# Reordering the start-up and the tail of a raw-semaphore GAT + residual + LayerNorm kernel: attention-vector load, first adjacency cast, last-batch exponentials, residual adds and norms

A Trainium2 kernel in raw Bass, reviewed for correctness before it was run.

## The reference

~~~python
import numpy as np
import jax
import jax.numpy as jnp
def _softmax(x, axis=-1):
    return jax.nn.softmax(x, axis=axis)
def _gelu(x):
    return jax.nn.gelu(x, approximate=True)
def _silu(x):
    return jax.nn.silu(x)
def _sigmoid(x):
    return jax.nn.sigmoid(x)
def _layernorm(x, axis=-1, eps=1e-5):
    m = jnp.mean(x, axis=axis, keepdims=True)
    v = jnp.var(x, axis=axis, keepdims=True)
    return (x - m) / jnp.sqrt(v + eps)
def _scatter_add(tgt, idx, src, axis=0):
    return tgt.at[idx].add(src)
def _segment_sum(src, seg, n):
    return jax.ops.segment_sum(src, seg, n)
kernel_name = 'mk_adj_resnorm_d1_adj_1024_91686d'
def setup_inputs(seed: int = 0):
    np.random.seed(seed)
    _w = jnp.asarray
    def _rec_inputs():
        import jax
        import jax.numpy as jnp
        _gk = jax.random.key(seed)
        x = -0.0002928 + 1 * jax.random.normal(jax.random.fold_in(_gk, 1), (32, 512, 1024), jnp.float32)
        _a = jax.random.bernoulli(jax.random.fold_in(_gk, 2), 0.03125, (32, 512, 512))
        _a = jnp.logical_or(_a, jnp.swapaxes(_a, -1, -2))
        _a = jnp.logical_or(_a, jnp.eye(512, dtype=bool))
        adj = _a.astype(jnp.int32)
        return x, adj
    x, adj = _rec_inputs()
    def _L0_gnn_setup():
        import jax, jax.numpy as jnp
        import numpy as np
        NEG_INF = -9000000000000000.0
        ALPHA = 0.2
        H, F = (16, 64)
        key = jax.random.key(seed)
        k1, k2, k3, k4, k5 = jax.random.split(key, 5)
        B, N, D = (8, 512, 1024)
        h = jax.random.normal(k1, (B, N, D), dtype=jnp.float32)
        adj = jax.random.randint(k2, (B, N, N), 0, 2, dtype=jnp.int32)
        adj_weight = jax.random.uniform(k3, (B, N, N), dtype=jnp.float32)
        W = jax.random.normal(k4, (1, D, D), dtype=jnp.float32) * (1.414 * (6.0 / (2 * D)) ** 0.5)
        a = jax.random.normal(k5, (1, H, 2 * F, 1), dtype=jnp.float32) * 0.1
        return {'h': h, 'adj': adj, 'adj_weight': adj_weight, 'W': W, 'a': a}
    _L0_gnn_all = _L0_gnn_setup()
    _L0_gnn_in = {k: v for k, v in _L0_gnn_all.items() if k in ('W', 'a', )}
    del _L0_gnn_all
    return {
        "x": x,
        "adj": adj,
        "L0_gnn_W": _L0_gnn_in["W"],
        "L0_gnn_a": _L0_gnn_in["a"],
    }
def reference(x, adj, L0_gnn_W, L0_gnn_a):
    import jax
    import jax.numpy as jnp
    def _L0_gnn_ref(h, adj, adj_weight, W, a):
        import jax, jax.numpy as jnp
        import numpy as np
        NEG_INF = -9000000000000000.0
        ALPHA = 0.2
        H, F = (16, 64)
        B, N, D = h.shape
        Wh = jnp.matmul(h, W)
        Wh = Wh.reshape(B, N, H, F).transpose(0, 2, 1, 3)
        Wh1 = jnp.matmul(Wh, a[:, :, :F, :])
        Wh2 = jnp.matmul(Wh, a[:, :, F:, :])
        e = jax.nn.leaky_relu(Wh1 + Wh2, negative_slope=ALPHA)
        mask = (adj == 0)[:, None, :, :]
        att = jnp.where(mask, NEG_INF, e)
        att = jax.nn.softmax(att, axis=-1)
        att = att * adj_weight[:, None, :, :]
        h_prime = jnp.matmul(att, Wh)
        h_prime = h_prime.transpose(0, 2, 1, 3).reshape(B, N, H * F)
        return jax.nn.elu(h_prime)
    x = _layernorm(x + _L0_gnn_ref(x, adj, adj, L0_gnn_W, L0_gnn_a), axis=-1)
    return x
_drawn_inputs = setup_inputs
def setup_inputs(seed=0):
    import zlib
    import numpy as np
    out = dict(_drawn_inputs(seed))
    spreads = {}
    factors = {}
    for name, (base, spread) in spreads.items():
        noise = np.random.default_rng([zlib.crc32(name.encode()), seed]).standard_normal(out[name].shape)
        drawn = base * np.exp(spread * noise) if base else spread * noise
        out[name] = jnp.asarray(drawn.astype(out[name].dtype))
    for name, factor in factors.items():
        out[name] = (out[name] * factor).astype(out[name].dtype)
    return out
~~~

## The kernel before

This version passed the check below.

~~~python
from contextlib import ExitStack
import concourse.bass as bass
from concourse import mybir
F32 = mybir.dt.float32
F32R = mybir.dt.float32r
BF16 = mybir.dt.bfloat16
I32 = mybir.dt.int32
ALU = mybir.AluOpType
ACT = mybir.ActivationFunctionType
AX = mybir.AxisListType
P = 128
BANK = 512
NEG_INF = -9000000000000000.0
ALPHA = 0.2
EPS = 1e-5
FAR = 1e30
def gat_resnorm(nc: bass.Bass, x, adj, W, a, out):
    B, N, D = x.shape
    H = a.shape[1]
    F = D // H
    T = N // P
    K = D // P
    C = D // BANK
    KC = K // C
    HC = H // C
    U = T * C
    R = 4
    PAIRS = B // 2
    assert (T, C, K, R) == (4, 2, 8, 4) and B % 2 == 0 and B >= 6
    with ExitStack() as ctx:
        def sb(name, shape, dt):
            return ctx.enter_context(nc.sbuf_tensor(name, shape, dt))
        def ps(name, shape, dt):
            return ctx.enter_context(nc.psum_tensor(name, shape, dt))
        def sem(name):
            return ctx.enter_context(nc.semaphore(name))
        w_hi = sb("w_hi", [P, K, D], F32R)
        w_lo = sb("w_lo", [P, K, D], F32R)
        x_sb = sb("x_sb", [P, 2, T, D], F32)
        xT_hi = sb("xT_hi", [P, 2, K, P], F32R)
        xT_lo = sb("xT_lo", [P, 2, K, P], F32R)
        wh_hi = sb("wh_hi", [P, T, D], F32R)
        wh_lo = sb("wh_lo", [P, T, D], F32R)
        adj_int = sb("adj_int", [P, T, N], I32)
        adj_r = sb("adj_r", [P, 2, N], F32R)
        adjT = sb("adjT", [P, T, T, P], F32R)
        v_sb = sb("v_sb", [P, T, D], F32)
        p_sb = sb("p_sb", [P, 2, D], F32)
        prod = sb("prod", [P, D], F32)
        a_sum = sb("a_sum", [P, H, F], F32)
        seen = sb("seen", [P, N], BF16)
        ident = sb("ident", [P, P], F32)
        ident_r = sb("ident_r", [P, P], F32R)
        zero = sb("zero", [P, 1], F32)
        eps = sb("eps", [P, 1], F32)
        minus_half = sb("minus_half", [P, 1], F32)
        e_row = sb("e_row", [P, T, H], F32)
        deg = sb("deg", [P, T], F32)
        masked = sb("masked", [P, T], F32)
        e_cap = sb("e_cap", [P, T], F32)
        n_low = sb("n_low", [P, T], F32)
        n_score = sb("n_score", [P, T], F32)
        e_act = sb("e_act", [P, T, H], F32)
        e_top = sb("e_top", [P, T, H], F32)
        row_max = sb("row_max", [P, T, H], F32)
        shifted = sb("shifted", [P, 2, T, H], F32)
        powers = sb("powers", [P, 2, T, H], F32)
        z_part = sb("z_part", [P, 2, T, H], F32)
        z_sum = sb("z_sum", [P, T, H], F32)
        z_inv = sb("z_inv", [P, T, H], F32)
        coef = sb("coef", [P, T, H], F32)
        stats = sb("stats", [P, T, C, 6], F32)
        mean_var = sb("mean_var", [P, T, 2], F32)
        var_eps = sb("var_eps", [P, T], F32)
        rstd = sb("rstd", [P, T], F32)
        mean_rstd = sb("mean_rstd", [P, T], F32)
        shift = sb("shift", [P, T], F32)
        units = ps("units", [P, R, BANK], F32)
        xT_ps = ps("xT_ps", [P, C, KC * P], F32)
        adjT_ps = ps("adjT_ps", [P, 2, T * P], F32)
        w_in = [[sem(f"w_in{c}_{k}") for k in range(K)] for c in range(C)]
        a_in = sem("a_in")
        x_in = [[sem(f"x_in{s}_{t}") for t in range(T)] for s in range(2)]
        y_out = [[sem(f"y_out{s}_{t}") for t in range(T)] for s in range(2)]
        adj_in = [sem(f"adj_in{t}") for t in range(T)]
        ident_zero = sem("ident_zero")
        consts = sem("consts")
        ident_r_done = sem("ident_r_done")
        adj_float = sem("adj_float")
        w_hi_done = sem("w_hi_done")
        w_lo_done = sem("w_lo_done")
        a_sum_done = sem("a_sum_done")
        xT_turned = sem("xT_turned")
        adj_turned = sem("adj_turned")
        wh_summed = sem("wh_summed")
        agg_summed = sem("agg_summed")
        xT_hi_done = sem("xT_hi_done")
        xT_lo_done = sem("xT_lo_done")
        adjT_done = sem("adjT_done")
        wh_hi_done = sem("wh_hi_done")
        wh_lo_done = sem("wh_lo_done")
        prod_done = sem("prod_done")
        e_done = sem("e_done")
        deg_done = sem("deg_done")
        step_done = sem("step_done")
        shifted_done = sem("shifted_done")
        powers_done = sem("powers_done")
        coef_done = sem("coef_done")
        v_done = sem("v_done")
        exp_done = sem("exp_done")
        neg_done = sem("neg_done")
        elu_done = sem("elu_done")
        res_done = sem("res_done")
        last_res_done = sem("last_res_done")
        stats_done = sem("stats_done")
        mean_var_done = sem("mean_var_done")
        eps_done = sem("eps_done")
        rstd_done = sem("rstd_done")
        mean_rstd_done = sem("mean_rstd_done")
        shift_done = sem("shift_done")
        normed = sem("normed")
        x_rows = x.rearrange("b (t p) d -> b t p d", p=P)
        out_rows = out.rearrange("b (t p) d -> b t p d", p=P)
        adj_rows = adj.rearrange("b (t p) n -> b t p n", p=P)
        w_rows = W.rearrange("a (k p) n -> (a k) p n", p=P)
        a_row = a.rearrange("a h (two f) c -> (a c) h two f", two=2)
        def cols(c):
            return slice(c * BANK, (c + 1) * BANK)
        def w_stage(k, c):
            return v_sb[:, k, cols(c)] if k < T else x_sb[:, 1, k - T, cols(c)]
        def batches(engine, batch):
            batch(0, 0, 0, True)
            batch(0, 1, 1, True)
            with engine.Fori(1, PAIRS - 1) as q:
                batch(q, 0, 2, True)
                batch(q, 1, 2, True)
            batch(PAIRS - 1, 0, 2, True)
            batch(PAIRS - 1, 1, 2, False)
        block = ctx.enter_context(nc.Block())
        @block.sync
        def _(sp):
            def load_x(q, s, t):
                sp.dma_start(x_sb[:, s, t, :], x_rows[2 * q + s, t]).then_inc(x_in[s][t], 16)
            def load_adj(q, s, t):
                sp.dma_start(adj_int[:, t, :], adj_rows[2 * q + s, t]).then_inc(adj_in[t], 16)
            def store_y(q, s, t):
                sp.wait_ge(normed, 8 * q + 4 * s + t + 1)
                sp.dma_start(out_rows[2 * q + s, t], x_sb[:, s, t, :]).then_inc(y_out[s][t], 16)
            def batch(q, s, before, more):
                qn, sn = (q, 1) if s == 0 else (q + 1, 0)
                qp = q if s == 1 else q - 1
                for t in range(T):
                    if more:
                        sp.wait_ge(adj_float, 8 * q + 4 * s + t + 1)
                        load_adj(qn, sn, t)
                    if before > 0:
                        store_y(qp, 1 - s, t)
                    if more:
                        if before == 0:
                            sp.wait_ge(w_lo_done, K + T + t + 1)
                        else:
                            sp.wait_ge(y_out[1 - s][t], 16 * (qp + 1))
                        load_x(qn, sn, t)
            load_x(0, 0, 0)
            for c in range(C):
                for k in range(K):
                    sp.dma_start(w_stage(k, c), w_rows[k][:, cols(c)]).then_inc(w_in[c][k], 16)
                if c == 0:
                    load_adj(0, 0, 0)
                    load_x(0, 0, 1)
                    sp.dma_start(p_sb[:, :, :].rearrange("p s d -> p (s d)"),
                                 a_row.rearrange("a h two f -> a (h two f)").partition_broadcast(P)
                                 ).then_inc(a_in, 16)
            for t in range(1, T):
                load_adj(0, 0, t)
                if t > 1:
                    load_x(0, 0, t)
            batches(sp, batch)
            for t in range(T):
                store_y(PAIRS - 1, 1, t)
            for s in range(2):
                for t in range(T):
                    sp.wait_ge(y_out[s][t], 16 * PAIRS)
        @block.gpsimd
        def _(pool):
            pool.memset(ident[:, :], 0.0).then_inc(ident_zero, 1)
            pool.memset(zero[:, :], 0.0).then_inc(consts, 1)
            pool.memset(eps[:, :], EPS).then_inc(consts, 1)
            pool.memset(minus_half[:, :], -0.5).then_inc(consts, 1)
            pool.wait_ge(ident_zero, 1)
            pool.affine_select(out=ident[:, :], in_=ident[:, :], compare_op=ALU.not_equal, fill=1.0,
                               base=0, pattern=[[-1, P]], channel_multiplier=1).then_inc(consts, 1)
            pool.wait_ge(consts, 4)
            def residual(q, s, t):
                n = 8 * q + 4 * s + t
                pool.wait_ge(elu_done, n + 1)
                pool.wait_ge(x_in[s][t], 16 * (q + 1))
                pool.tensor_tensor(x_sb[:, s, t, :], p_sb[:, t % 2, :], x_sb[:, s, t, :],
                                   ALU.add).then_inc(res_done, 1)
            def norm_factors(q, s, t):
                n = 8 * q + 4 * s + t
                pool.wait_ge(mean_var_done, n + 1)
                pool.tensor_tensor(var_eps[:, t:t + 1], mean_var[:, t, 1:2], eps[:, :],
                                   ALU.add).then_inc(eps_done, 1)
                pool.wait_ge(eps_done, n + 1)
                pool.tensor_tensor(rstd[:, t:t + 1], var_eps[:, t:t + 1], minus_half[:, :],
                                   ALU.pow).then_inc(rstd_done, 1)
                pool.wait_ge(rstd_done, n + 1)
                pool.tensor_tensor(mean_rstd[:, t:t + 1], mean_var[:, t, 0:1], rstd[:, t:t + 1],
                                   ALU.mult).then_inc(mean_rstd_done, 1)
                pool.wait_ge(mean_rstd_done, n + 1)
                pool.tensor_tensor(shift[:, t:t + 1], zero[:, :], mean_rstd[:, t:t + 1],
                                   ALU.subtract).then_inc(shift_done, 1)
            def batch(q, s, before, more):
                qp = q if s == 1 else q - 1
                if before > 0:
                    for t in range(T):
                        residual(qp, 1 - s, t)
                        norm_factors(qp, 1 - s, t)
            batches(pool, batch)
            residual(PAIRS - 1, 1, 0)
            for t in range(T):
                if t + 1 < T - 1:
                    residual(PAIRS - 1, 1, t + 1)
                norm_factors(PAIRS - 1, 1, t)
        @block.tensor
        def _(pe):
            def turn_x(q, s, t, before):
                n = 8 * q + 4 * s + t
                pe.wait_ge(x_in[s][t], 16 * (q + 1))
                for c in range(C):
                    if before > 0 or t > 0:
                        pe.wait_ge(xT_lo_done, 2 * n - 2 + c + 1)
                    for k in range(KC):
                        mm = pe.transpose(xT_ps[:, c, k * P:(k + 1) * P],
                                          x_sb[:, s, t, (KC * c + k) * P:(KC * c + k + 1) * P], ident[:, :])
                    mm.then_inc(xT_turned, 1)
            def turn_adj(q, s, t, before):
                n = 8 * q + 4 * s + t
                pe.wait_ge(adj_float, n + 1)
                if before > 0 or t > 1:
                    pe.wait_ge(adjT_done, n - 1)
                for j in range(T):
                    mm = pe.matmul(adjT_ps[:, t % 2, j * P:(j + 1) * P], adj_r[:, t % 2, j * P:(j + 1) * P],
                                   ident_r[:, :], start=True, stop=True)
                mm.then_inc(adj_turned, 1)
            def wh_unit(q, s, t, c, before):
                n = 8 * q + 4 * s + t
                u = C * t + c
                bank = units[:, u % R, :]
                if u >= R:
                    pe.wait_ge(prod_done, 16 * q + 8 * s + u - R + 1)
                elif before > 0:
                    pe.wait_ge(v_done, 16 * q + 8 * s - R + u + 1)
                if c == 0:
                    pe.wait_ge(xT_lo_done, 2 * n + 2)
                for k in range(K):
                    if before == 0 and u < C:
                        pe.wait_ge(w_lo_done, K * c + k + 1)
                    passes = [(xT_hi, w_hi), (xT_hi, w_lo), (xT_lo, w_hi)]
                    for i, (xs, ws) in enumerate(passes):
                        mm = pe.matmul(bank, xs[:, t % 2, k, :], ws[:, k, cols(c)],
                                       start=(k == 0 and i == 0), stop=(k == K - 1 and i == 2))
                mm.then_inc(wh_summed, 1)
            def agg_unit(q, s, t, c):
                a_unit = C * t + c
                bank = units[:, a_unit % R, :]
                if a_unit < R:
                    pe.wait_ge(prod_done, 16 * q + 8 * s + R + a_unit + 1)
                else:
                    pe.wait_ge(v_done, 16 * q + 8 * s + a_unit - R + 1)
                pe.wait_ge(adjT_done, 8 * q + 4 * s + t + 1)
                for j in range(T):
                    if t == 0:
                        pe.wait_ge(wh_lo_done, 16 * q + 8 * s + C * j + c + 1)
                    for i, wh in enumerate((wh_hi, wh_lo)):
                        mm = pe.matmul(bank, adjT[:, t, j, :], wh[:, j, cols(c)],
                                       start=(j == 0 and i == 0), stop=(j == T - 1 and i == 1))
                mm.then_inc(agg_summed, 1)
            def batch(q, s, before, more):
                for t in range(T):
                    wh_unit(q, s, t, 0, before)
                    if t < T - 1:
                        turn_x(q, s, t + 1, before)
                    turn_adj(q, s, t, before)
                    wh_unit(q, s, t, 1, before)
                if more:
                    qn, sn = (q, 1) if s == 0 else (q + 1, 0)
                    turn_x(qn, sn, 0, 1)
                for t in range(T):
                    for c in range(C):
                        agg_unit(q, s, t, c)
            pe.wait_ge(consts, 4)
            pe.wait_ge(ident_r_done, 1)
            turn_x(0, 0, 0, 0)
            batches(pe, batch)
        @block.scalar
        def _(act):
            def split_x(q, s, t):
                n = 8 * q + 4 * s + t
                for c in range(C):
                    act.wait_ge(xT_turned, 2 * n + c + 1)
                    act.activation(xT_hi[:, t % 2, KC * c:KC * (c + 1), :],
                                   xT_ps[:, c, :].rearrange("p (k i) -> p k i", i=P),
                                   ACT.Identity).then_inc(xT_hi_done, 1)
            def adj_to_float(q, s, t, before):
                n = 8 * q + 4 * s + t
                act.wait_ge(adj_in[t], 16 * (2 * q + s + 1))
                if before > 0 or t > 1:
                    act.wait_ge(adj_turned, n - 1)
                    act.wait_ge(deg_done, n - 1)
                act.activation(adj_r[:, t % 2, :], adj_int[:, t, :], ACT.Identity).then_inc(adj_float, 1)
            def keep_adj(q, s, t):
                act.wait_ge(adj_turned, 8 * q + 4 * s + t + 1)
                act.activation(adjT[:, t, :, :], adjT_ps[:, t % 2, :].rearrange("p (j i) -> p j i", i=P),
                               ACT.Identity).then_inc(adjT_done, 1)
            def split_wh(q, s, t, c):
                u = C * t + c
                act.wait_ge(wh_summed, 16 * q + 8 * s + u + 1)
                act.activation(wh_hi[:, t, cols(c)], units[:, u % R, :], ACT.Identity).then_inc(wh_hi_done, 1)
            def exp_v(q, s, t, before):
                n = 8 * q + 4 * s + t
                act.wait_ge(v_done, 16 * q + 8 * s + 2 * t + 2)
                if before > 1 or t > 1:
                    act.wait_ge(res_done, n - 1)
                act.activation(p_sb[:, t % 2, :], v_sb[:, t, :], ACT.Exp).then_inc(exp_done, 1)
            def norm(q, s, t):
                act.wait_ge(shift_done, 8 * q + 4 * s + t + 1)
                act.activation(x_sb[:, s, t, :], x_sb[:, s, t, :], ACT.Identity,
                               bias=shift[:, t:t + 1], scale=rstd[:, t:t + 1]).then_inc(normed, 1)
            def batch(q, s, before, more):
                qp = q if s == 1 else q - 1
                for t in range(T):
                    adj_to_float(q, s, t, before)
                    split_wh(q, s, t, 0)
                    if before > 0:
                        exp_v(qp, 1 - s, t, before)
                    if t < T - 1:
                        split_x(q, s, t + 1)
                    keep_adj(q, s, t)
                    if before > 0 and t > 0:
                        norm(qp, 1 - s, t - 1)
                    split_wh(q, s, t, 1)
                if more:
                    qn, sn = (q, 1) if s == 0 else (q + 1, 0)
                    split_x(qn, sn, 0)
                act.wait_ge(shifted_done, 4 * q + 2 * s + 2)
                act.activation(powers[:, :, :, :], shifted[:, :, :, :], ACT.Exp).then_inc(powers_done, 1)
                if before > 0:
                    norm(qp, 1 - s, T - 1)
            act.wait_ge(consts, 4)
            act.activation(ident_r[:, :], ident[:, :], ACT.Identity).then_inc(ident_r_done, 1)
            split_x(0, 0, 0)
            for c in range(C):
                for k in range(K):
                    act.wait_ge(w_in[c][k], 16)
                    act.activation(w_hi[:, k, cols(c)], w_stage(k, c), ACT.Identity).then_inc(w_hi_done, 1)
            batches(act, batch)
            for t in range(T):
                exp_v(PAIRS - 1, 1, t, 2)
                if t > 0:
                    norm(PAIRS - 1, 1, t - 1)
            norm(PAIRS - 1, 1, T - 1)
        @block.vector
        def _(dve):
            def split_x(q, s, t):
                n = 8 * q + 4 * s + t
                for c in range(C):
                    dve.wait_ge(xT_hi_done, 2 * n + c + 1)
                    dve.tensor_tensor(xT_lo[:, t % 2, KC * c:KC * (c + 1), :],
                                      xT_ps[:, c, :].rearrange("p (k i) -> p k i", i=P),
                                      xT_hi[:, t % 2, KC * c:KC * (c + 1), :].bitcast(F32),
                                      ALU.subtract).then_inc(xT_lo_done, 1)
            def split_wh(q, s, t, c, before):
                u = C * t + c
                n_u = 16 * q + 8 * s + u
                dve.wait_ge(wh_hi_done, n_u + 1)
                dve.tensor_tensor(wh_lo[:, t, cols(c)], units[:, u % R, :], wh_hi[:, t, cols(c)].bitcast(F32),
                                  ALU.subtract).then_inc(wh_lo_done, 1)
                if before > 0 or t > 0:
                    dve.wait_ge(e_done, n_u - 1)
                dve.tensor_tensor(prod[:, cols(c)].rearrange("p (h f) -> p h f", f=F),
                                  units[:, u % R, :].rearrange("p (h f) -> p h f", f=F),
                                  a_sum[:, HC * c:HC * (c + 1), :], ALU.mult).then_inc(prod_done, 1)
            def score(q, s, t, c):
                dve.wait_ge(prod_done, 16 * q + 8 * s + 2 * t + c + 1)
                dve.tensor_reduce(e_row[:, t, HC * c:HC * (c + 1)],
                                  prod[:, cols(c)].rearrange("p (h f) -> p h f", f=F),
                                  AX.X, ALU.add).then_inc(e_done, 1)
            def count(q, s, t, before):
                dve.wait_ge(adj_float, 8 * q + 4 * s + t + 1)
                if before > 0 or t > 0:
                    dve.wait_ge(deg_done, 8 * q + 4 * s + t)
                dve.tensor_scalar(seen[:, :], adj_r[:, t % 2, :].bitcast(F32), 0.0, None, ALU.not_equal, ALU.add,
                                  accum_out=deg[:, t:t + 1]).then_inc(deg_done, 1)
            STEPS = 11
            def rows(m):
                return m[:, :].unsqueeze(2).to_broadcast([P, T, H])
            def row_bounds(q, s):
                base = STEPS * (2 * q + s)
                dve.wait_ge(deg_done, 8 * q + 4 * s + T)
                dve.tensor_scalar(masked[:, :], deg[:, :], -1.0, float(N), ALU.mult, ALU.add
                                  ).then_inc(step_done, 1)
                dve.tensor_scalar(e_cap[:, :], deg[:, :], FAR, NEG_INF, ALU.mult, ALU.add
                                  ).then_inc(step_done, 1)
                dve.wait_ge(step_done, base + 1)
                dve.tensor_scalar(n_low[:, :], masked[:, :], FAR, -FAR, ALU.mult, ALU.add
                                  ).then_inc(step_done, 1)
                dve.wait_ge(step_done, base + 3)
                dve.tensor_scalar(n_score[:, :], n_low[:, :], NEG_INF, None, ALU.min).then_inc(step_done, 1)
            def coefs(q, s, before):
                b = 2 * q + s
                base = STEPS * b
                dve.wait_ge(e_done, U * b + U)
                dve.scalar_tensor_tensor(out=e_act[:, :, :], in0=e_row[:, :, :], scalar=ALPHA,
                                         in1=e_row[:, :, :], op0=ALU.mult, op1=ALU.max).then_inc(step_done, 1)
                dve.wait_ge(step_done, base + 5)
                dve.tensor_tensor(e_top[:, :, :], e_act[:, :, :], rows(e_cap), ALU.min).then_inc(step_done, 1)
                dve.wait_ge(step_done, base + 6)
                dve.tensor_tensor(row_max[:, :, :], e_top[:, :, :], rows(n_score), ALU.max
                                  ).then_inc(step_done, 1)
                dve.wait_ge(step_done, base + 7)
                dve.tensor_tensor(shifted[:, 0, :, :], e_top[:, :, :], row_max[:, :, :], ALU.subtract
                                  ).then_inc(shifted_done, 1)
                dve.tensor_tensor(shifted[:, 1, :, :], rows(n_score), row_max[:, :, :], ALU.subtract
                                  ).then_inc(shifted_done, 1)
                dve.wait_ge(powers_done, b + 1)
                dve.tensor_tensor(z_part[:, 0, :, :], powers[:, 0, :, :], rows(deg), ALU.mult
                                  ).then_inc(step_done, 1)
                dve.tensor_tensor(z_part[:, 1, :, :], powers[:, 1, :, :], rows(masked), ALU.mult
                                  ).then_inc(step_done, 1)
                dve.wait_ge(step_done, base + 9)
                dve.tensor_tensor(z_sum[:, :, :], z_part[:, 0, :, :], z_part[:, 1, :, :], ALU.add
                                  ).then_inc(step_done, 1)
                dve.wait_ge(step_done, base + 10)
                dve.reciprocal(z_inv[:, :, :], z_sum[:, :, :]).then_inc(step_done, 1)
                dve.wait_ge(step_done, base + 11)
                if before > 0:
                    dve.wait_ge(v_done, 16 * q + 8 * s)
                dve.tensor_tensor(coef[:, :, :], powers[:, 0, :, :], z_inv[:, :, :], ALU.mult
                                  ).then_inc(coef_done, 1)
            def scale(q, s, t, c, before):
                a_unit = C * t + c
                dve.wait_ge(agg_summed, 16 * q + 8 * s + a_unit + 1)
                if a_unit == 0:
                    dve.wait_ge(coef_done, 2 * q + s + 1)
                if c == 0 and before > 0:
                    dve.wait_ge(elu_done, 8 * q + 4 * s + t - T + 1)
                dve.tensor_tensor(v_sb[:, t, cols(c)].rearrange("p (h f) -> p h f", f=F),
                                  units[:, a_unit % R, :].rearrange("p (h f) -> p h f", f=F),
                                  coef[:, t, HC * c:HC * (c + 1)].unsqueeze(2).to_broadcast([P, HC, F]),
                                  ALU.mult).then_inc(v_done, 1)
            def elu(q, s, t):
                n = 8 * q + 4 * s + t
                dve.wait_ge(exp_done, n + 1)
                dve.tensor_scalar(p_sb[:, t % 2, :], p_sb[:, t % 2, :], 1.0, -1.0, ALU.min, ALU.add
                                  ).then_inc(neg_done, 1)
                dve.wait_ge(neg_done, n + 1)
                dve.tensor_tensor(p_sb[:, t % 2, :], v_sb[:, t, :], p_sb[:, t % 2, :], ALU.max
                                  ).then_inc(elu_done, 1)
            def half_stats(q, s, t, before):
                n = 8 * q + 4 * s + t
                dve.wait_ge(res_done, n + 1)
                if before > 1:
                    dve.wait_ge(mean_var_done, n - T + 1)
                for c in range(C):
                    dve.bn_stats(stats[:, t, c, :], x_sb[:, s, t, cols(c)]).then_inc(stats_done, 1)
            def wait_for_stats(q, s, t, before):
                n = 8 * q + 4 * s + t
                dve.wait_ge(stats_done, 2 * n + 2)
                if before > 1:
                    dve.wait_ge(shift_done, n - T + 1)
            def row_stats(t):
                dve.bn_aggr(mean_var[:, t, :], stats[:, t, :, :].rearrange("p c s -> p (c s)")
                            ).then_inc(mean_var_done, 1)
            def batch(q, s, before, more):
                qp = q if s == 1 else q - 1
                for t in range(T):
                    split_wh(q, s, t, 0, before)
                    score(q, s, t, 0)
                    if t < T - 1:
                        split_x(q, s, t + 1)
                    count(q, s, t, before)
                    if before > 0:
                        elu(qp, 1 - s, t)
                    if t == T - 1:
                        row_bounds(q, s)
                    split_wh(q, s, t, 1, before)
                    if before > 0 and t < T - 1:
                        half_stats(qp, 1 - s, t, before)
                        wait_for_stats(qp, 1 - s, t, before)
                    score(q, s, t, 1)
                    if before > 0 and t < T - 1:
                        row_stats(t)
                coefs(q, s, before)
                scale(q, s, 0, 0, before)
                scale(q, s, 0, 1, before)
                if before > 0:
                    half_stats(qp, 1 - s, T - 1, before)
                    wait_for_stats(qp, 1 - s, T - 1, before)
                scale(q, s, 1, 0, before)
                if before > 0:
                    row_stats(T - 1)
                scale(q, s, 1, 1, before)
                if more:
                    qn, sn = (q, 1) if s == 0 else (q + 1, 0)
                    split_x(qn, sn, 0)
                else:
                    elu(q, s, 0)
                scale(q, s, 2, 0, before)
                scale(q, s, 2, 1, before)
                if not more:
                    elu(q, s, 1)
                scale(q, s, 3, 0, before)
                scale(q, s, 3, 1, before)
            def finish(q, s, t):
                half_stats(q, s, t, 2)
                wait_for_stats(q, s, t, 2)
                row_stats(t)
            split_x(0, 0, 0)
            for c in range(C):
                for k in range(K):
                    dve.wait_ge(w_hi_done, K * c + k + 1)
                    dve.tensor_tensor(w_lo[:, k, cols(c)], w_stage(k, c), w_hi[:, k, cols(c)].bitcast(F32),
                                      ALU.subtract).then_inc(w_lo_done, 1)
                if c == 0:
                    dve.wait_ge(a_in, 16)
                    a_two = p_sb[:, :, :].rearrange("p s d -> p (s d)").rearrange(
                        "p (h two f) -> p h two f", h=H, two=2)
                    dve.tensor_tensor(a_sum[:, :, :], a_two[:, :, 0, :], a_two[:, :, 1, :], ALU.add
                                      ).then_inc(a_sum_done, 1)
            dve.wait_ge(a_sum_done, 1)
            batches(dve, batch)
            last = (PAIRS - 1, 1)
            finish(*last, 0)
            elu(*last, 2)
            finish(*last, 1)
            elu(*last, 3)
            dve.wait_ge(elu_done, T * B)
            dve.tensor_tensor(x_sb[:, 1, T - 1, :], p_sb[:, (T - 1) % 2, :], x_sb[:, 1, T - 1, :], ALU.add
                              ).then_inc(last_res_done, 1)
            finish(*last, 2)
            dve.wait_ge(last_res_done, 1)
            for c in range(C):
                dve.bn_stats(stats[:, T - 1, c, :], x_sb[:, 1, T - 1, cols(c)]).then_inc(stats_done, 1)
            wait_for_stats(*last, T - 1, 2)
            row_stats(T - 1)
def kernel(x, adj, L0_gnn_W, L0_gnn_a):
    import numpy as np
    import concourse.bacc as bacc
    from concourse.bass_utils import run_bass_kernel_spmd
    nc = bacc.Bacc("TRN2", target_bir_lowering=False, num_devices=1)
    arrays = {"x": x, "adj": adj, "W": L0_gnn_W, "a": L0_gnn_a}
    arrays = {f"in_{k}": np.ascontiguousarray(v) for k, v in arrays.items()}
    args = [nc.dram_tensor(k, v.shape, mybir.dt.from_np(v.dtype), kind="ExternalInput").ap()
            for k, v in arrays.items()]
    out = nc.dram_tensor("out", arrays["in_x"].shape, F32, kind="ExternalOutput").ap()
    gat_resnorm(nc, *args, out)
    r = run_bass_kernel_spmd(nc, [arrays], core_ids=[0])
    return r.results[0]["out"]
~~~

## The change

The change shortens the ends of the pipeline, where there is no neighbouring batch to overlap with. At the start, the load and sum of `a` move behind all of the weight pieces, and the first adjacency tile is cast between the two weight halves. At the end, the Scalar engine runs the first exponential of the last batch as soon as its powers are done, then the other three, and only then the norms. The last two residual adds move from GpSimd to the Vector engine, so GpSimd keeps only residuals 0 and 1 and the norm factors.

~~~diff
--- before.py
+++ after.py
@@ -167,11 +167,11 @@
                     sp.dma_start(w_stage(k, c), w_rows[k][:, cols(c)]).then_inc(w_in[c][k], 16)
                 if c == 0:
                     load_adj(0, 0, 0)
                     load_x(0, 0, 1)
-                    sp.dma_start(p_sb[:, :, :].rearrange("p s d -> p (s d)"),
-                                 a_row.rearrange("a h two f -> a (h two f)").partition_broadcast(P)
-                                 ).then_inc(a_in, 16)
+            sp.dma_start(p_sb[:, :, :].rearrange("p s d -> p (s d)"),
+                         a_row.rearrange("a h two f -> a (h two f)").partition_broadcast(P)
+                         ).then_inc(a_in, 16)
             for t in range(1, T):
                 load_adj(0, 0, t)
                 if t > 1:
                     load_x(0, 0, t)
@@ -218,11 +218,10 @@
                         residual(qp, 1 - s, t)
                         norm_factors(qp, 1 - s, t)
             batches(pool, batch)
             residual(PAIRS - 1, 1, 0)
+            residual(PAIRS - 1, 1, 1)
             for t in range(T):
-                if t + 1 < T - 1:
-                    residual(PAIRS - 1, 1, t + 1)
                 norm_factors(PAIRS - 1, 1, t)
         @block.tensor
         def _(pe):
             def turn_x(q, s, t, before):
@@ -330,9 +329,10 @@
                                bias=shift[:, t:t + 1], scale=rstd[:, t:t + 1]).then_inc(normed, 1)
             def batch(q, s, before, more):
                 qp = q if s == 1 else q - 1
                 for t in range(T):
-                    adj_to_float(q, s, t, before)
+                    if before > 0 or t > 0:
+                        adj_to_float(q, s, t, before)
                     split_wh(q, s, t, 0)
                     if before > 0:
                         exp_v(qp, 1 - s, t, before)
                     if t < T - 1:
@@ -345,8 +345,10 @@
                     qn, sn = (q, 1) if s == 0 else (q + 1, 0)
                     split_x(qn, sn, 0)
                 act.wait_ge(shifted_done, 4 * q + 2 * s + 2)
                 act.activation(powers[:, :, :, :], shifted[:, :, :, :], ACT.Exp).then_inc(powers_done, 1)
+                if not more:
+                    exp_v(q, s, 0, before)
                 if before > 0:
                     norm(qp, 1 - s, T - 1)
             act.wait_ge(consts, 4)
             act.activation(ident_r[:, :], ident[:, :], ACT.Identity).then_inc(ident_r_done, 1)
@@ -354,14 +356,15 @@
             for c in range(C):
                 for k in range(K):
                     act.wait_ge(w_in[c][k], 16)
                     act.activation(w_hi[:, k, cols(c)], w_stage(k, c), ACT.Identity).then_inc(w_hi_done, 1)
+                if c == 0:
+                    adj_to_float(0, 0, 0, 0)
             batches(act, batch)
+            for t in range(1, T):
+                exp_v(PAIRS - 1, 1, t, 2)
             for t in range(T):
-                exp_v(PAIRS - 1, 1, t, 2)
-                if t > 0:
-                    norm(PAIRS - 1, 1, t - 1)
-            norm(PAIRS - 1, 1, T - 1)
+                norm(PAIRS - 1, 1, t)
         @block.vector
         def _(dve):
             def split_x(q, s, t):
                 n = 8 * q + 4 * s + t
@@ -512,40 +515,43 @@
                 if not more:
                     elu(q, s, 1)
                 scale(q, s, 3, 0, before)
                 scale(q, s, 3, 1, before)
-            def finish(q, s, t):
-                half_stats(q, s, t, 2)
+            def last_residual(q, s, t):
+                dve.wait_ge(elu_done, 8 * q + 4 * s + t + 1)
+                dve.tensor_tensor(x_sb[:, s, t, :], p_sb[:, t % 2, :], x_sb[:, s, t, :], ALU.add
+                                  ).then_inc(last_res_done, 1)
+            def last_stats(q, s, t):
+                if t < 2:
+                    half_stats(q, s, t, 2)
+                else:
+                    dve.wait_ge(last_res_done, t - 1)
+                    for c in range(C):
+                        dve.bn_stats(stats[:, t, c, :], x_sb[:, s, t, cols(c)]).then_inc(stats_done, 1)
                 wait_for_stats(q, s, t, 2)
                 row_stats(t)
             split_x(0, 0, 0)
             for c in range(C):
                 for k in range(K):
                     dve.wait_ge(w_hi_done, K * c + k + 1)
                     dve.tensor_tensor(w_lo[:, k, cols(c)], w_stage(k, c), w_hi[:, k, cols(c)].bitcast(F32),
                                       ALU.subtract).then_inc(w_lo_done, 1)
-                if c == 0:
-                    dve.wait_ge(a_in, 16)
-                    a_two = p_sb[:, :, :].rearrange("p s d -> p (s d)").rearrange(
-                        "p (h two f) -> p h two f", h=H, two=2)
-                    dve.tensor_tensor(a_sum[:, :, :], a_two[:, :, 0, :], a_two[:, :, 1, :], ALU.add
-                                      ).then_inc(a_sum_done, 1)
+            dve.wait_ge(a_in, 16)
+            a_two = p_sb[:, :, :].rearrange("p s d -> p (s d)").rearrange(
+                "p (h two f) -> p h two f", h=H, two=2)
+            dve.tensor_tensor(a_sum[:, :, :], a_two[:, :, 0, :], a_two[:, :, 1, :], ALU.add
+                              ).then_inc(a_sum_done, 1)
             dve.wait_ge(a_sum_done, 1)
             batches(dve, batch)
             last = (PAIRS - 1, 1)
-            finish(*last, 0)
+            last_stats(*last, 0)
             elu(*last, 2)
-            finish(*last, 1)
+            last_residual(*last, 2)
+            last_stats(*last, 1)
             elu(*last, 3)
-            dve.wait_ge(elu_done, T * B)
-            dve.tensor_tensor(x_sb[:, 1, T - 1, :], p_sb[:, (T - 1) % 2, :], x_sb[:, 1, T - 1, :], ALU.add
-                              ).then_inc(last_res_done, 1)
-            finish(*last, 2)
-            dve.wait_ge(last_res_done, 1)
-            for c in range(C):
-                dve.bn_stats(stats[:, T - 1, c, :], x_sb[:, 1, T - 1, cols(c)]).then_inc(stats_done, 1)
-            wait_for_stats(*last, T - 1, 2)
-            row_stats(T - 1)
+            last_residual(*last, 3)
+            last_stats(*last, 2)
+            last_stats(*last, 3)
 def kernel(x, adj, L0_gnn_W, L0_gnn_a):
     import numpy as np
     import concourse.bacc as bacc
     from concourse.bass_utils import run_bass_kernel_spmd
~~~

## The check

The check is the build for the chip, then a run in the instruction-level simulator with its race detector on. The run must end, and the outputs must be finite and agree with the reference within bounds. The ways it can end:

A. it passes
B. a data race: two accesses to the same memory (SBUF, PSUM or DRAM) that nothing orders, a PSUM bank conflict among them
C. a semaphore race: a wait that different increments can meet, or an increment or clear that is not ordered with a wait and can change what the wait sees
D. deadlock or hang: instructions wait on each other for ever, whether the build finds the cycle, the simulator stops, or the run times out
E. NaN or inf turns up in an output or on the way
F. wrong values: finite, but they differ from the reference by more than the check allows
G. a read of memory that was never written or still holds another tile's data, or an access out of bounds
H. the build refuses the kernel: no space, an operand or instruction that the hardware rules do not allow, or a check of the builder such as low-precision accumulation
I. the chip stops the program with an error

## The review, before the run

Write base = 8(PAIRS-1)+4 for the first row tile of the last batch.

**Start-up.**
- The `a` load into `p_sb` now follows every weight load. SP waits on nothing before it, so `dve.wait_ge(a_in, 16)` is met. `a_sum` is first read in `split_wh`, after `dve.wait_ge(a_sum_done, 1)`.
- The first overwrite of `p_sb` is `exp_v` in batch (0,1). It waits for `v_done` 2, which DVE posts after its `a_sum_done` wait. Safe.
- `adj_to_float(0, 0, 0, 0)` runs once before the batches, and `if before > 0 or t > 0` drops the old call, so `adj_float` still counts one per tile. It needs `adj_in[0]`, whose DMA is queued after the c=0 pieces with no wait ahead of it. The reload of `adj_int[:, 0]` still waits for `adj_float` 1.

**Counts in the tail.**
- `exp_done`: tile 0 inside the last batch, then `range(1, T)`. That is four increments in order with no duplicate.
- `res_done`: GpSimd ends at base+2. The largest waits are base+2, in `exp_v` for t=3 and `half_stats` for t=1. Nothing waits for base+3.
- `last_res_done`: two DVE increments. `dve.wait_ge(last_res_done, t - 1)` asks for 1 and 2. The wait for 1 comes with both issued, but they complete in order on one engine, as `step_done` base+1 already does.
- `stats_done` still gains two per tile in order 0 to 3, and `normed` keeps its order.

**Deadlock.**
- `exp_v` for t=0 needs `v_done` from `scale` (0,0) and (0,1), plus `res_done` base-1. DVE posts the former after `powers_done`, which ACT has already issued.
- `norm(prev, 3)` needs `row_stats(T - 1)`, which DVE issues before it waits in `elu(q, s, 0)`.
- `exp_v` 1 needs `v_done` 4 and `res_done` base. `exp_v` 2 and 3 need GpSimd residuals 0 and 1, which need only `elu` 0 and 1 from the DVE batch.
- GpSimd now issues both residuals before `norm_factors`, so ACT can delay every last norm without blocking an exponential. No cycle.

**Buffer reuse.**
- `p_sb[:, 0]`: residual 0, then `exp_v` 2 through `res_done` base+1, then `elu`, then `last_residual`, which waits for `elu_done` base+3. `p_sb[:, 1]` is the same with base+2 and base+4.
- `rstd` and `shift`: `exp_v` 0 now precedes `norm(prev, 3)`, so the old argument needs rechecking. Columns 0 to 2 were read by norms inside the t loop, before `exp_v` 0. Column 3 is rewritten only after `mean_var_done` base+4, which depends on `exp_v` 3, after `norm(prev, 3)` on ACT.
- `stats[:, 2]` and `stats[:, 3]` skip the explicit `mean_var_done` wait. DVE has already seen `res_done` base+1, posted after GpSimd's `norm_factors(prev, 3)` waited for `mean_var_done` base. That covers both.
- `mean_var` keeps its `shift_done` wait in `wait_for_stats`.

**Least trusted place.** `last_residual` for t=2 updates `x_sb[:, 1, 2, :]` on DVE without the `x_in` wait that GpSimd's `residual` had. The order is transitive: PE waits for `x_in` in `turn_x`, both halves post `xT_turned`, ACT posts `xT_hi_done`, and DVE waits for it in `split_x`. This orders DVE after the DMA write and after PE's reads. The earlier version relied on the same chain for t=3. ACT's norm reads the result through `mean_var_done` and `shift_done`.

**Shapes, numerics, build.** Operands, dtypes and arithmetic are unchanged. The moved adds are fp32 SBUF operands starting at partition 0. No PSUM access or bank assignment changes.

A 90%, B 4%, C 2%, D 2%, E 0.3%, F 1%, G 0.3%, H 0.3%, I 0.1%.

Forecast: A

## The result

The version passed the check.

## Which parts matter

Each of these was run through the same check:

- the change without its part at lines 171 to 173 (from `sp.dma_start(p_sb[:, :, :].rearrange("p s d -> p (s d)"),`) of the kernel before: passed the check

## Why

Write base = 8(PAIRS-1)+4 for tile 0 of the last batch. The version passed, and each moved piece keeps an order that the code spells out.

**Attention vector.** Nothing else touches `p_sb` until the first `exp_v`, in batch (0,1). That call waits for `v_done` 2, which DVE can post only after `dve.wait_ge(a_sum_done, 1)`. The sum itself stands behind `dve.wait_ge(a_in, 16)`, and SP issues the load with no wait before it. The run without the part at lines 171 to 173 also passed, so correctness does not depend on which of these two places the load is queued in.

**First adjacency cast.** `adj_to_float(0, 0, 0, 0)` is matched by the guard `if before > 0 or t > 0:`, so `adj_float` still rises once per tile. Without the guard, tile 0 would be cast twice. Every later `adj_float` wait could then be met one cast early, and `adj_r` could be rewritten while PE or DVE read it (not run).

**Exponentials of the last batch.** `exp_v(q, s, 0, before)` gives tile 0 and `for t in range(1, T):` gives the other three, so `exp_done` counts four. Leaving `range(T)` would have run tile 0 twice and put `exp_done` one ahead of the data (not run).

**Slot reuse in `p_sb`.** `exp_v` for tiles 0 to 3 waits for `res_done` base-1, base, base+1 and base+2. GpSimd's last residual posts exactly base+2, so no wait asks for an increment that has moved to DVE.

**Residuals on DVE.** `dve.wait_ge(elu_done, 8 * q + 4 * s + t + 1)` orders each add after the `elu` that wrote `p_sb`. The adds give `last_res_done` two increments, and `dve.wait_ge(last_res_done, t - 1)` asks for 1 and 2. Asking for `t` would have waited for 3 and hung (not run). `last_residual` has no `x_in` wait, but DVE has passed PE's `x_in` wait through `xT_turned`, `xT_hi_done` and `split_x`. The kernel before already used that chain for tile 3.

**GpSimd order.** On GpSimd, `residual(PAIRS - 1, 1, 1)` stands before all four `norm_factors`. On DVE, `half_stats` of tile 1 stands before `row_stats` of tile 1. Suppose residual 1 had been put after `norm_factors` 1. GpSimd would wait for `mean_var_done` base+2, which DVE posts only after it gets `res_done` base+2 from that residual, and both would stop (not run).

**`stats`, `rstd` and `shift`.** Tiles 2 and 3 of `last_stats` have no `mean_var_done` wait. GpSimd posts `res_done` base+1 only after `norm_factors` of the previous batch's tile 3, which waits for `mean_var_done` base, and DVE takes that `res_done` in `last_stats` 0. Column 3 of `rstd` and `shift` is rewritten only after `mean_var_done` base+4. That needs `exp_v` 3, which stands behind the previous batch's last `norm` on ACT.

The numbers are unchanged: the same operations run on the same operands, and the add that moves to DVE stays fp32. Only tile 2's add moves: the kernel before already ran tile 3's on DVE, although the paragraph under The change says that the last two moved.

**Not settled.** Only the `a` load was tested apart. The other parts were run only together, so their safety rests on reading plus the whole pass. No timing is shown, so whether the ends became shorter is open.

## On a chip

A pass in the simulator gives no chip timing and no chip numerics. The wait for `last_res_done` 1 with both adds issued relies on VectorE completing the two adds in order, which the Trainium skill's page "PSUM — Partial Sum Buffer" supports by calling that queue strict FIFO. The accuracy of `ACT.Exp` and of GpSimd's `ALU.pow` on silicon against the check's bounds was not run.

## The review in hindsight

The forecast of A was right. The deciding step was the count of `res_done`: GpSimd ends at base+2, and no remaining `exp_v` or `half_stats` asks for base+3. With that came the transitive orders for `x_sb`, `stats` and the column 3 factors, each traced to a wait.

Two lines are looser than the code. The review says residuals 0 and 1 "need only `elu` 0 and 1 from the DVE batch". On GpSimd they also stand behind `norm_factors` of the previous batch's tile 3, which needs that batch's `row_stats(T - 1)`. DVE issues that earlier, so the conclusion holds, and the review itself uses this position in its `stats` argument. `residual` also waits for `x_in`, which the SP loads satisfy. The review also speaks of "the moved adds", but only tile 2's add moves; tile 3's was on DVE before.

The review called the missing `x_in` wait in `last_residual` the least trusted place. It closed it with the PE, ACT and DVE chain, and the pass agrees.

## What to carry to other kernels

When work moves from one engine to another at the tail of a raw-semaphore pipeline, recount the semaphore it used to increment and find the largest value still waited for. For every wait dropped in the move, name the chain of waits that replaces it. When a call is pulled out of a loop, check that the loop skips exactly that trip. When instructions change order on one engine, list what the postponed ones still read and what rewrites it.
